# A change to a kernel

A Trainium2 kernel in raw Bass. Each change is traced through the code before it is run; then its result is given, and at the end why.

## The inputs

The reference program's inputs, by name, type and shape:

~~~text
L0_attn_x: float32 [2, 1024, 256]
L0_attn_norm_w: float32 [256]
L0_attn_norm_b: float32 [256]
L0_attn_x_proj_w: float32 [256, 256]
L0_attn_dt_proj_w: float32 [256, 128]
L0_attn_dt_proj_b: float32 [256]
L0_attn_A_log: float32 [256, 64]
L0_attn_D_param: float32 [256]
L0_attn_out_proj_w: float32 [256, 256]
L0_ffn_gate_w: float32 [64, 256]
L0_ffn_gate_bias: float32 [64]
L0_ffn_w_up_shared: float32 [256, 512]
L0_ffn_w_down_shared: float32 [512, 256]
L0_ffn_w1_experts: float32 [64, 256, 128]
L0_ffn_w2_experts: float32 [64, 128, 256]
~~~

## The kernel

This version passes the check below. Parts that the changes do not touch are left out, as marked.

~~~python
import numpy as np
import concourse.bass as bass
from concourse import mybir
from contextlib import ExitStack
P = 128
T = 2048
NBATCH = 2
L = T // NBATCH
D = 256
N = 64
RANK = 128
PERIOD = 64
EXPERTS, TOPK, GROUPS, TOPG = 64, 6, 8, 4
INTER, SHARED = 128, 512
SCALE = 2.5
EPS = 1e-5
BIG = 1e30
TT = T // P
BLK = 8
CH = D // BLK
PAIRS = CH // 2
SL = NBATCH * PAIRS
GRP = 8
PRE = 1
NPRE = PRE * SL
LATE = (BLK - 1) * SL + 7
COMB = 2
ON_PE = 4
EARLY = 16
MBUF = 3
NPAIR = 80
SLOTS = SL // 2 * (BLK - 1 - PRE)
REST = 14
FIRST = 2
DEFER = 0
NMT = 2 * NPAIR
NXT = NMT
DLEAD, GLEAD, ULEAD = 2, 4, 3
SUB = 4
NPK = 4
NGS = 4
GSLEAD = 8
YPART = {1: (0, 6), 3: (6, 11), 5: (11, 16)}
assert LATE == (BLK - 1) * SL + GSLEAD - 1 and NMT >= (T * TOPK + EXPERTS * (P - 1)) // P
PARTS = 3
ROWS = PARTS * 2 * SUB
RING = 18
def state_space_and_experts(nc, x, xprojT, dtT, vecs, A_l, outT, gateT, gbias, w_up, w_down, w_exp, out):
    f32, bf16 = mybir.dt.float32, mybir.dt.bfloat16
    i32, u32 = mybir.dt.int32, mybir.dt.uint32
    ALU, ACT, AX = mybir.AluOpType, mybir.ActivationFunctionType, mybir.AxisListType
    ctx = ExitStack()
    with ctx:
        def sb(name, shape, dt=f32):
            return ctx.enter_context(nc.sbuf_tensor(name, shape, dt))
        def sem(name):
            return ctx.enter_context(nc.semaphore(name))
        pk_d = nc.dram_tensor("pk_d", (NBATCH * D // (2 * SUB), P, 512), bf16, kind="Internal").ap()
        xg_d = nc.dram_tensor("xg_d", (NXT * P, D), f32, kind="Internal").ap()
        xs_d = nc.dram_tensor("xs_d", (T, D), f32, kind="Internal").ap()
        yg_d = nc.dram_tensor("yg_d", (NMT * P, D), f32, kind="Internal").ap()
        g_d = nc.dram_tensor("g_d", (D, NBATCH, L), f32, kind="Internal").ap()
        ys_d = nc.dram_tensor("ys_d", (D, NBATCH, L), f32, kind="Internal").ap()
        map_d = nc.dram_tensor("map_d", (2 * P, 1), u32, kind="Internal").ap()
        X = sb("X", [P, TT, D])
        XN = sb("XN", [P, TT, D])
        xnT = sb("xnT", [P, 2, T])
        vec = sb("vec", [P, 2, 4])
        wn = sb("wn", [P, TT, TOPK])
        slot = sb("slot", [P, TOPK, TT], i32)
        emap = sb("emap", [1, 2 * P], u32)
        ident = sb("ident", [P, P])
# ... lines 73 to 75 left out
        CB = sb("CB", [P, NBATCH, PERIOD, 32])
        H = sb("H", [P, 2 * GRP, L])
        U = sb("U", [P, 4, L])
        GS = sb("GS", [P, 2, L])
        PK = sb("PK", [P, NPK, 512], bf16)
        sel = sb("sel", [P, SUB, P], bf16)
        YS = sb("YS", [P, 2, P])
        XG = sb("XG", [P, MBUF, 2, D])
        WE = sb("WE", [P, MBUF, 2, 2 * INTER + D])
        W1 = WE[:, :, :, 0:2 * INTER].rearrange("p a u (k i) -> p a u k i", k=2)
        W2 = WE[:, :, :, 2 * INTER:]
        XT = sb("XT", [P, 2, 2, P])
        RL = sb("RL", [P, 2, P])
        AS = sb("AS", [P, 2, P])
        YO = sb("YO", [P, MBUF, 2, D])
        ps = ctx.enter_context(nc.psum_tensor("ps", [P, 8, 512], f32))
# ... lines 92 to 102 left out
        l_t = [H[:, 8, :], H[:, 10, :]]
        prt3 = [flat(GS[:, :, :]), flat(H[:, 11:13, :])]
        prt = [flat(H[:, 9:10, :]), YO[:, 0:2, :, :].rearrange("p m u d -> p (m u d)").bitcast(bf16)
               .rearrange("p (a t) -> p a t", t=L)]
        gslot = [X[:, 4 * n:4 * n + 4, :].rearrange("p a d -> p (a d)") for n in range(NGS)]
        wup = WE[:, 0, :, :]
        wdn = WE[:, 1, :, :].rearrange("p u (k m) -> p (u k) m", k=2)
        hid = [WE[:, 2, 0, :], WE[:, 2, 1, :], XG[:, 0, :, :].rearrange("p u d -> p (u d)"),
               XG[:, 1, :, :].rearrange("p u d -> p (u d)")]
        scaled = [XT[:, u, k, :] for u in range(2) for k in range(2)] + [RL[:, 0, :], RL[:, 1, :], AS[:, 0, :], AS[:, 1, :]]
        wo = sb("wo", [P, 2, D])
        dwo = sb("dwo", [P, 2, D])
        yT = X[:, :, :].rearrange("p a d -> p (a d)").rearrange("p (h b t) -> p h b t", h=2, b=NBATCH)
        sc = U[:, 2, :]
        scb = U[:, 0, :]
        ra = U[:, 1, :]
        rb = H[:, 7, :]
        OH = [H[:, 8 + k // 2, k % 2 * 512:(k % 2 + 1) * 512].bitcast(bf16) for k in range(TOPK)]
        pos = H[:, 11, :]
# ... lines 122 to 144 left out
        x_again = sem("x_again")
# ... lines 146 to 213 left out
        comb = sem("comb")
        scaled_ident = sem("scaled_ident")
        rows_summed = sem("rows_summed")
# ... lines 217 to 227 left out
        s_mo = [sem(f"moe_stored{b}") for b in range(MBUF)]
        s_y = [sem(f"y_{k}_loaded") for k in ("first_half", "second_half", "last_block", "last_groups")]
        s_g = [sem(f"rows_gathered{b}") for b in range(RING)]
        s_os = [sem(f"out_stored{b}") for b in range(2)]
        def row(n):
            n %= RING
            return WE[:, n // 4, n % 4 // 2, n % 2 * D:(n % 2 + 1) * D] if n < 12 else XG[:, (n - 12) // 2, n % 2, :]
        def at_least_0(value):
            return max(value, 0) if isinstance(value, int) else value
        def vector_tile(i):
            return i < NPRE or i >= LATE or i % 4 == 3
        def on_gpsimd(it, c):
            return not vector_tile(it * SL + c) if isinstance(it, int) else c % 4 != 3
        def by_gpsimd(it, c):
            if isinstance(it, int):
                return sum(not vector_tile(i) for i in range(it * SL + c))
            return (it - PRE) * (SL // 4 * 3) + c // 4 * 3 + min(c % 4, 3)
        def by_vector(it, c):
            if isinstance(it, int):
                return sum(vector_tile(i) for i in range(it * SL + c))
            return NPRE + (it - PRE) * (SL // 4) + c // 4
        def by_dma(it, c):
            if isinstance(it, int):
                return sum(not vector_tile(i) and i % 2 == 0 for i in range(it * SL + c))
            return (it - PRE) * (SL // 2) + (c + 1) // 2
        def by_act(it, c):
            if isinstance(it, int):
                return sum(not vector_tile(i) and i % 4 == 1 for i in range(it * SL + c))
            return (it - PRE) * (SL // 4) + (c + 2) // 4
        def dma_slot(c):
            return c // 2 % NGS
        def act_slot(c):
            return c // 4 % 2
        def g_rows_dma(it, c):
            return on_gpsimd(it, c) and c % 2 == 0
        def g_copy_act(it, c):
            return on_gpsimd(it, c) and c % 4 == 1
        def two_g(it, c):
            return isinstance(it, int) and (it * SL + c < NPRE or it * SL + c >= LATE)
        def half_g(it, c):
            return not two_g(it, c) and not on_gpsimd(it, c)
        def a_tile(c):
            return ps[:, 2 * (c % 2):2 * (c % 2) + 2, :].rearrange("p a c -> p (a c)")
        def copy_step(i, k):
            return {(NPRE + 1, 0): 28, (NPRE + 1, 1): 29, (NPRE + 5, 0): 30}.get((i, k), i - 8 + 2 * k)
        def copies(it, s):
            n = it * SL + s if isinstance(it, int) else 3 * SL + s
            return [(k, i - n + s) for i in range(n, n + 10) for k in range(2)
                    if NPRE <= i < LATE and i % 4 == 1 and copy_step(i, k) == n]
        def beyond(it, c):
            return isinstance(it, int) and it * SL + c >= BLK * SL
        PAIR_SLOT = [n for n in range(FIRST, SLOTS - 2) if (n - FIRST) % REST != REST - 1][:NPAIR]
        assert len(PAIR_SLOT) == NPAIR
        def pair_in(n):
            return PAIR_SLOT.index(n) if n in PAIR_SLOT else None
        def pairs_until(n):
            return sum(a <= n for a in PAIR_SLOT)
        def rows_in(s):
            return [((s - COMB) // 2, ON_PE // 2 * (s % 2) + k) for k in range(ON_PE // 2)] if COMB <= s < COMB + 2 * TT else []
        def sums(t):
            return ps[:, 6, 0:D]
        def added(t, k):
            return 3 * t + k - ON_PE + 1
        block = ctx.enter_context(nc.Block())
        JOBS = ([(kind, 2 * g + h, who) for g in range(4) for kind, who in (("xn2T", "dve"), ("xnT", "act")) for h in range(2)]
                + [("dpre", q, "act") for q in range(3)] + [("dt", q, "dve") for q in range(2)]
                + [("dpre", 3, "act")] + [("dt", q, "dve") for q in range(2, 4)]
                + [("logit", q, "act") for q in range(2)] + [("B", q, "act") for q in range(4)]
                + [("C", q, "dve") for q in range(2)]
                + [("prefix", q, "act") for q in range(4)] + [("dt", q, "dve") for q in range(4, 8)])
        JN = {(k, q): n for n, (k, q, _) in enumerate(JOBS)}
        def bank_user(n):
            return n - 8 if n < 36 else n - 4
        def job_bank(n):
            return n % 8 if n < 36 else n - 36
        assert JN["prefix", 0] == 32 and JN["dt", 4] == 36 and [job_bank(JN["B", q]) for q in (2, 3)] == [4, 5]
        SH_FIRST, SH_LAST = 12, 24
        def shared_bank(step):
            return 4 + step % 2 if step < SH_LAST else 6
        def evac_no(n):
            return sum(1 for _, _, c in JOBS[:n + 1] if c == JOBS[n][2])
        @block.sync
        def _(sp):
# ... lines 311 to 325 left out
            def store_zeros(first, last):
                for c in range(first, last):
                    sp.dma_start(zr[:, 8 * c:8 * c + 8, :], zeros).then_inc(zeros_stored, 16)
# ... lines 329 to 334 left out
            def load_rates(block_no, b):
                sp.dma_start(Acur[:, b, :], Aneg[:, bass.ds(block_no * PAIRS, PAIRS)]).then_inc(s_acur[b], 16)
            def load_sub(block_no, q):
                sub = q // (PAIRS // SUB) * (D // (2 * SUB)) + q % (PAIRS // SUB)
                sp.dma_start(PK[:, q % NPK, :],
                             pk_d[bass.ds(block_no * (PAIRS // SUB) + sub, 1)].rearrange("s (c r) t -> (s r) c t", r=16))\
                    .then_inc(s_pk[q % NPK], 16)
            def load_g(block_no, c):
                b, pair = c // PAIRS % NBATCH, c % PAIRS
                for d2 in (1, 0):
                    sp.dma_start(gslot[dma_slot(c)][d2 * N:(d2 + 1) * N, :],
                                 g_d[bass.ds(block_no * CH + 2 * pair + d2, 1), b, :].broadcast_to((N, L)))\
                        .then_inc(s_gs[dma_slot(c)], 16)
# ... lines 348 to 384 left out
            def load_inputs(p):
                sp.dma_start(XG[:, p % MBUF, :, :],
                             xg_d[p * 2 * P:(p + 1) * 2 * P, :].rearrange("(u p) d -> p u d", p=P))\
                    .then_inc(s_mx[p % MBUF], 16)
            def experts_of(p):
                return [sp.value_load(emap[0:1, bass.ds(p * 2 + u, 1)], min_val=0, max_val=EXPERTS - 1)
                        for u in range(2)]
            def load_weights(es, p):
                for u in range(2):
                    sp.dma_start(WE[:, p % MBUF, u, :],
                                 w_exp[bass.ds(es[u], 1)].rearrange("e p n -> (e p) n")).then_inc(s_we[p % MBUF], 16)
            def store_group(F, blk, s):
                par = s // GRP % 2
                sp.wait_ge(y_evac, F + 1)
                b, half = (s // PAIRS), (s // GRP) % 2
                for d2 in range(2):
                    dst = ys_d.rearrange("(k w g q) b (r c) -> k w b q r g c", k=BLK, w=2, q=2, r=PERIOD)
                    dst = dst[bass.ds(blk, 1), half, b, d2].rearrange("k r g c -> (k r) g c")
                    src = YS[d2:P - 1 + d2:2, par, :].rearrange("r (g c) -> r g c", g=GRP)
                    sp.dma_start(dst, src).then_inc(s_ys[par], 16)
            def body(it, moe):
                for s in range(SL):
                    if it == 0 and s == 20:
                        sp.wait_ge(sh_copied, TT)
                        sp.dma_start(xs_d.rearrange("(k p) d -> p k d", p=P), X[:, :, :]).then_inc(xs_stored, 16)
                    if it == BLK - 2 and s == 0:
                        sp.dma_start(XN[:, :, :], xs_d.rearrange("(k p) d -> p k d", p=P)).then_inc(x_again, 16)
                    if it == PRE and s == 2 * FIRST - 4:
                        sp.wait_ge(scattered, 16 * TT * TOPK)
                        for p in range(MBUF):
                            load_inputs(p)
                            load_weights(experts_of(p), p)
                    if s % PAIRS == 0:
                        if not beyond(it, s + PAIRS):
                            sp.wait_ge(scan_done, it * SL + s)
                            load_rates(it + s // PAIRS, 1 - s // PAIRS)
                    if s % SUB == 0:
                        q = s // SUB + NPK - 1
                        if not beyond(it, q * SUB):
                            sp.wait_ge(dt_bcast, it * SL + (q - NPK + 1) * SUB + 1)
                            load_sub(it + q // (SL // SUB), q % (SL // SUB))
                    c = s + GSLEAD
                    if not beyond(it, c) and g_rows_dma(it, c):
                        n = by_gpsimd(it, c - 2 * NGS)
                        sp.wait_ge(xs_stored, 16)
                        if not isinstance(n, int) or it * SL + c - 2 * NGS >= NPRE:
                            sp.wait_ge(u_pool, n + 3)
                        load_g(it + c // SL, c % SL)
                    if s % GRP == GRP - 1:
                        F = it * 4 + s // GRP - 1
                        if not (isinstance(F, int) and F < 0):
                            ps_, pblk = ((s - GRP), it) if s >= GRP else (s - GRP + SL, it - 1)
                            store_group(F, pblk, ps_)
                    if it == BLK - 1 and s == 2 * GRP - 1:
                        sp.wait_ge(u_pool, by_gpsimd(BLK, 0) + 2)
                        for par in range(2):
                            sp.wait_ge(s_ys[par], 32 * ((BLK - 1) * 2))
                        sp.dma_start(yT[:, 0, :, :], ys_d[0:P, :, :]).then_inc(s_y[0], 16)
                        sp.dma_start(yT[0:P - CH, 1, :, :], ys_d[P:D - CH, :, :]).then_inc(s_y[1], 16)
                    if it == BLK - 1 and s == 26:
                        for par in range(2):
                            sp.wait_ge(s_ys[par], 32 * (BLK * 2 - 1))
                        sp.dma_start(yT[P - CH:, 1, 0, :], ys_d[D - CH:D, 0, :]).then_inc(s_y[2], 16)
                    if moe and s % 2 == 1:
                        n = (it - PRE) * (SL // 2) + s // 2
                        done, taken = pair_in(n - 2), pair_in(n)
                        if done is not None and done + MBUF < NPAIR:
                            es = experts_of(done + MBUF)
                            sp.wait_ge(moe_L2, done + 2)
                            load_weights(es, done + MBUF)
                        if taken is not None and taken + MBUF < NPAIR:
                            sp.wait_ge(moe_T, taken + 1)
                            load_inputs(taken + MBUF)
                        if done is not None:
                            sp.wait_ge(moe_out, done + 3)
                            sp.dma_start(yg_d[done * 2 * P:(done + 1) * 2 * P, :].rearrange("(u p) d -> p u d", p=P),
                                         YO[:, done % MBUF, :, :]).then_inc(s_mo[done % MBUF], 16)
            for it in range(PRE):
                body(it, False)
# ... lines 464 to 471 left out
            for k in range(TT):
                sp.wait_ge(out_ready, k + 1)
                sp.dma_start(out[k * P:(k + 1) * P, :], XN[:, k, :]).then_inc(s_os[k % 2], 16)
            for par in range(2):
                sp.wait_ge(s_os[par], 16 * TT // 2)
            for par in range(MBUF):
                sp.wait_ge(s_mo[par], 16 + 16 * len(range(par, NPAIR, MBUF)))
                sp.wait_ge(s_mx[par], 16 * len(range(par, NPAIR, MBUF)))
                sp.wait_ge(s_we[par], 32 * len(range(par, NPAIR, MBUF)))
        @block.gpsimd
        def _(pool):
            nc.gpsimd.memset(CB[:, :, :, :], 0.0).then_inc(zero_set, 1)
            nc.gpsimd.memset(ident[:, :], 0.0).then_inc(pchain, 1)
            nc.gpsimd.memset(sel[:, :, :], 0.0).then_inc(pchain, 1)
            pool.wait_ge(pchain, 1)
            nc.gpsimd.affine_select(out=ident[:, :], in_=ident[:, :], compare_op=ALU.not_equal, fill=1.0,
                                    base=0, pattern=[[-1, P]], channel_multiplier=1).then_inc(consts, 1)
# ... lines 489 to 494 left out
            for par in range(MBUF):
                nc.gpsimd.memset(YS[:, 0, 3 + par:4 + par], 0.0).then_inc(s_mo[par], 16)
            nc.gpsimd.iota(iota_e, pattern=[[1, EXPERTS]], base=0, channel_multiplier=0,
                           allow_small_or_imprecise_dtypes=True).then_inc(consts, 1)
            nc.gpsimd.iota(pid, pattern=[[P, 2]], base=0, channel_multiplier=1,
                           allow_small_or_imprecise_dtypes=True).then_inc(consts, 1)
            pool.wait_ge(pchain, 4)
            tv = tri.rearrange("p (g h) -> p g h", g=GROUPS)
            nc.gpsimd.affine_select(out=tv, in_=tv, compare_op=ALU.is_gt, fill=0.0, base=0,
                                    pattern=[[1, GROUPS], [-1, GROUPS]], channel_multiplier=0)\
                .then_inc(consts, 1)
            nc.gpsimd.affine_select(out=ltri, in_=ltri, compare_op=ALU.is_gt, fill=0.0, base=0,
                                    pattern=[[1, P]], channel_multiplier=-1).then_inc(consts, 1)
            pool.wait_ge(consts, 6)
            for a in range(PARTS):
                for g in range(4):
                    pool.wait_ge(sel_ready, 4 * a + g)
                    v = sel[32 * g:32 * g + 32, :, :].rearrange("p j (h n) -> p j h n", h=2)
                    nc.gpsimd.affine_select(out=v, in_=v, compare_op=ALU.not_equal, fill=1.0, base=-2 * SUB * a,
                                            pattern=[[-2, SUB], [-1, 2], [0, N]], channel_multiplier=1)\
                        .then_inc(sel_ready, 1)
            pool.wait_ge(sel_ready, 4 * PARTS)
            def scatter(n):
                k, t = n // TT, n % TT
                pool.indirect_dma_start(xg_d, bass.IndirectOffsetOnAxis(ap=slot[:, k, t:t + 1].bitcast(u32), axis=0),
                                        XN[:, t, :], None).then_inc(scattered, 16)
            def body(it):
                for s in range(SL):
                    c = s + GLEAD
                    if not beyond(it, c) and on_gpsimd(it, c):
                        rows = gslot[dma_slot(c)] if g_rows_dma(it, c) else GS[:, act_slot(c), :]
                        if g_rows_dma(it, c):
                            pool.wait_ge(s_gs[dma_slot(c)], (by_dma(it, c) - dma_slot(c)) * 32 // NGS + 32)
                        else:
                            pool.wait_ge(g_copied, 2 * by_act(it, c) + 2)
                        pool.wait_ge(scan_done, it * SL + c - 3)
                        b = c // PAIRS % NBATCH
                        nc.gpsimd.tensor_tensor(U[:, c % 4, :], rows, B2[:, b * L:(b + 1) * L],
                                                ALU.mult).then_inc(u_pool, 1)
                    i = it * SL + c - NPRE
                    if 0 <= i < 4 * (DEFER // 3) and i % 4 != 2:
                        scatter(TT * TOPK - DEFER + i // 4 * 3 + min(i % 4, 2))
                    n = it * SL + c - (LATE - EARLY)
                    if n == 0:
                        for par in range(MBUF):
                            pool.wait_ge(s_mo[par], 16 + 16 * len(range(par, NPAIR, MBUF)))
                    if 0 <= n < EARLY:
                        gather(n)
            def gather(n):
                t, k = n // TOPK, n % TOPK
                if t >= 3 and k < ON_PE:
                    pool.wait_ge(rows_summed, t - 2)
                elif t >= 3:
                    pool.wait_ge(comb, added(t - 3, k))
                pool.indirect_dma_start(row(n), None, yg_d,
                                        bass.IndirectOffsetOnAxis(ap=slot[:, k, t:t + 1].bitcast(u32), axis=0))\
                    .then_inc(s_g[n % RING], 16)
            def weight(k):
                pool.wait_ge(oh_ready, TOPK)
                if k >= 2:
                    pool.wait_ge(wn_summed, k - 1)
                nc.gpsimd.tensor_tensor(weighted[k % 2], OH[k], sc, ALU.mult).then_inc(oh_sc, 1)
            for k in range(TOPK):
                weight(k)
            pool.wait_ge(slots_ready, 1)
            pool.wait_ge(zeros_stored, 16 * (NXT // 8 + 4))
            for n in range(TT * TOPK - DEFER):
                scatter(n)
# ... lines 563 to 570 left out
        def _(act):
            act.wait_ge(stats_ready, 1)
            nc.scalar.activation(rstd[:, :, :], rtmp[:, :, :], ACT.Sqrt).then_inc(sqrt_ready, 1)
            for t in range(TT):
                act.wait_ge(xn_ready, t + 1)
                nc.scalar.activation(XN2[:, t, :], XN[:, t, :], ACT.Copy, scale=rstd[:, 1, t:t + 1]).then_inc(xn2_ready, 1)
            for q in range(8):
                act.wait_ge(job_done, JN["xnT", q] + 1)
# ... lines 579 to 581 left out
            for q in range(4):
                n = JN["dpre", q]
                act.wait_ge(job_done, n + 1)
                nc.scalar.copy(dpre[:, 512 * q:512 * q + 512], ps[:, job_bank(n), :]).then_inc(act_evac, 1)
            def log_of_one_plus(q):
                act.wait_ge(exp_ready, q + 1)
                if q >= 2:
                    act.wait_ge(g_stored, 16 * 2)
                nc.scalar.activation(l_t[q % 2], e_t[q], ACT.Ln, bias=1.0).then_inc(ln_ready, 1)
            def exp_of(q):
                act.wait_ge(z_ready, q + 1)
                nc.scalar.activation(e_t[q], e_t[q], ACT.Exp).then_inc(exp_ready, 1)
            def first_part(q, kind):
                act.wait_ge(g_done if kind else dt_done, q + 1)
                if q >= 2:
                    act.wait_ge(parts_stored, 16 * 12)
                nc.scalar.copy(prt3[q % 2][:, 2 * kind, :], upper(l_t[q % 2] if kind else z_t[q]))\
                    .then_inc(first_g if kind else first_t, 1)
            def second_part(q, kind):
                act.wait_ge(rest_g if kind else rest_t, q + 1)
                nc.scalar.copy(prt3[q % 2][:, 2 * kind + 1, :], upper(u_t[q % 2] if kind else e_t[q]))\
                    .then_inc(second_g if kind else second_t, 1)
# ... lines 604 to 622 left out
            for q in range(4):
                n = JN["B", q]
                act.wait_ge(job_done, n + 1)
                nc.scalar.copy(B2[:, 512 * q:512 * q + 512], ps[:, job_bank(n), :]).then_inc(act_evac, 1)
            act.wait_ge(wend_in, 16)
            for h in range(2):
                nc.scalar.activation(dwo[:, h, :], wo[:, h, :], ACT.Copy, scale=vec[:, h, 3:4]).then_inc(dwo_ready, 1)
            def shared_steps(first, last):
                for s in range(first, last):
# ... lines 632 to 639 left out
                    else:
                        t = 4 * q + i - 4
                        act.wait_ge(sh_mm, t + 1)
                        nc.scalar.copy(X[:, t, :], bank[:, 0:D]).then_inc(sh_copied, 1)
            shared_steps(0, SH_FIRST)
            for q in range(4):
                n = JN["prefix", q]
                act.wait_ge(job_done, n + 1)
                dst = pos if q < 2 else tot
                nc.scalar.copy(dst[:, 512 * (q % 2):512 * (q % 2) + 512], ps[:, job_bank(n), :]).then_inc(act_evac, 1)
            shared_steps(SH_FIRST, 20)
            exp_of(2)
# ... lines 652 to 666 left out
            def decay(it, c):
                b, pair = c // PAIRS % NBATCH, c % PAIRS
                if pair == 0:
                    act.wait_ge(s_acur[b], (it + c // SL + 1) * 16)
                act.wait_ge(dt_bcast, it * SL + c + 1)
                nc.scalar.activation(a_tile(c), a_tile(c), ACT.Exp, scale=Acur[:, b, pair:pair + 1]).then_inc(a_ready, 1)
            def turn(h, b, first, last):
                yv = yT[:, h, b, :].rearrange("p (r c) -> p c r", r=PERIOD)[:, first:last, :]
                zv = xnT[:, h, b * L:(b + 1) * L].rearrange("p (c r) -> p c r", r=PERIOD)[:, first:last, :]
                nc.scalar.copy(zv, yv).then_inc(y_turned, 1)
            def scale_ident(m):
                t, k = m // ON_PE, m % ON_PE
                if m == 0:
                    act.wait_ge(consts, 1)
                    act.wait_ge(slots_ready, 1)
                if t >= 2:
                    act.wait_ge(rows_summed, t - 1)
                nc.scalar.activation(scaled[m % len(scaled)], ident[:, :], ACT.Copy, scale=wn[:, t, k:k + 1])\
                    .then_inc(scaled_ident, 1)
            def evac_group(F, par):
                if isinstance(F, int) and F < 0:
                    return
                act.wait_ge(y_filled, F + 1)
                act.wait_ge(s_ys[par], at_least_0((F - par) * 16))
                nc.scalar.copy(YS[:, par, :], ps[:, 7, 0:P]).then_inc(y_evac, 1)
            def body(it, moe):
                for s in range(SL):
                    if not beyond(it, s + DLEAD):
                        decay(it, s + DLEAD)
                    if it == 0 and s % 2 == 1 and SH_LAST + s // 2 < 2 * TT:
                        shared_steps(SH_LAST + s // 2, SH_LAST + s // 2 + 1)
                    i = s // 2
                    n = (it - PRE) * (SL // 2) + i
                    done, middle, taken = ((pair_in(n - k) if moe and s % 2 == 0 else None) for k in (2, 1, 0))
                    if done is not None:
                        outputs(done)
                    if middle is not None:
                        m = middle + 1
                        act.wait_ge(moe_L1, m)
                        nc.scalar.activation(RL[:, :, :], ps[:, 4, 0:2 * P].rearrange("p (u t) -> p u t", u=2), ACT.Relu)\
                            .then_inc(moe_relu, 1)
                        act.wait_ge(moe_relu, m)
                        act.wait_ge(moe_L2, m)
                        nc.scalar.activation(AS[:, :, :], RL[:, :, :], ACT.Square).then_inc(moe_sq, 1)
                    if taken is not None:
                        act.wait_ge(moe_T, taken + 1)
                        nc.scalar.copy(XT[:, :, :, :].rearrange("p u k t -> p (u k t)"), ps[:, 6, :]).then_inc(moe_xT, 1)
                    for k, c in copies(it, s):
                        act.wait_ge(ga_bcast, 2 * by_act(it, c) + k + 1)
                        if k == 0 and not (isinstance(it, int) and it * SL + c - 8 < NPRE):
                            act.wait_ge(u_pool, by_gpsimd(it, c - 8) + 3)
                        nc.scalar.copy(GS[:, act_slot(c), 512 * k:512 * k + 512], ps[:, 5, :]).then_inc(g_copied, 1)
                    if it == BLK - 1 and s in (20, 21):
                        if s == 20:
                            act.wait_ge(s_y[0], 16)
                        turn(0, s - 20, 0, PERIOD // 4)
                    if it == BLK - 1 and s == SL - 1:
                        act.wait_ge(s_y[1], 16)
                        act.wait_ge(s_y[2], 16)
                        turn(1, 0, 0, PERIOD // 4)
                    if it == BLK - 1:
                        for t, k in rows_in(s + 1):
                            scale_ident(t * ON_PE + k)
                    if s % GRP == 5:
                        evac_group(it * 4 + s // GRP - 1, (s // GRP - 1) % 2)
            def outputs(p):
                act.wait_ge(moe_L2, p + 2)
                act.wait_ge(s_mo[p % MBUF], p // MBUF * 16 + 16)
                nc.scalar.copy(YO[:, p % MBUF, :, :].rearrange("p u d -> p (u d)"), ps[:, 6, :]).then_inc(moe_out, 1)
            for c in range(DLEAD):
                decay(0, c)
            for it in range(PRE):
                body(it, False)
            for it in range(PRE, BLK - 1):
                body(it, True)
            body(BLK - 1, False)
            for t, k in rows_in(SL + 1):
                scale_ident(t * ON_PE + k)
            evac_group(BLK * 4 - 1, 1)
            act.wait_ge(s_y[3], 32)
            for c in (0, 8):
                turn(1, 1, c, c + 8)
        @block.vector
        def _(dve):
            count = [0]
            def link(ins):
                count[0] += 1
                ins.then_inc(chain, 1)
                dve.wait_ge(chain, count[0])
            V = nc.vector
# ... lines 757 to 767 left out
            link(V.tensor_tensor(nwt[:, 0, :], nwt[:, 0, :], mv[:, :, 1], ALU.mult))
            V.tensor_scalar(rtmp[:, 1, :], nwt[:, 0, :], EPS, None, ALU.add).then_inc(stats_ready, 1)
            dve.wait_ge(sqrt_ready, 1)
            link(V.reciprocal(rstd[:, :, :], rstd[:, :, :]))
# ... lines 772 to 775 left out
            for k in range(TT):
                V.tensor_scalar(XN[:, k, :], X[:, k, :], mv[:, k, 0:1], rstd[:, 0, k:k + 1],
                                ALU.subtract, ALU.mult).then_inc(xn_ready, 1)
            dve.wait_ge(w_in, 80)
            for q in range(8):
# ... lines 781 to 783 left out
                V.tensor_scalar(xn2T[:, h, 512 * g4:512 * g4 + 512], ps[:, job_bank(n), :], vec[:, h, 0:1], vec[:, h, 1:2],
                                ALU.mult, ALU.add).then_inc(dve_evac, 1)
            def steps_of_two(h):
                two = (2 * h, 2 * h + 1)
                for q in two:
# ... lines 789 to 796 left out
                    dve.wait_ge(dve_evac, evac_no(n))
                    V.scalar_tensor_tensor(e_t[q], z_t[q], -1.0, z_t[q], ALU.mult, ALU.min).then_inc(z_ready, 1)
                for q in two:
                    b = q % 2
# ... lines 801 to 811 left out
                for q in two:
                    b = q % 2
                    V.tensor_tensor(l_t[b], z_t[q], xn2T[:, h, b * L:(b + 1) * L], ALU.mult).then_inc(g_done, 1)
                for q in two:
                    V.tensor_tensor(e_t[q], z_t[q], upper(z_t[q]), ALU.subtract).then_inc(rest_t, 1)
# ... lines 817 to 842 left out
            dve.wait_ge(a_exp, 1)
            V.tensor_scalar(Aneg[:, 0:P], Aneg[:, 0:P], -1.0, None, ALU.mult).then_inc(aneg_ready, 1)
            V.memset(Aneg[:, P:], 0.0).then_inc(aneg_ready, 1)
            bc8 = lambda a: a.unsqueeze(2).broadcast_to((P, P, 8))
# ... lines 847 to 883 left out
            for k in range(TOPK):
                dve.wait_ge(oh_sc, k + 1)
                V.tensor_reduce(wn[:, :, k], t64(weighted[k % 2]), AX.X, ALU.add).then_inc(wn_summed, 1)
            dve.wait_ge(wn_summed, TOPK)
            wsum = small[:, 640:656]
            link(V.tensor_reduce(wsum, wn[:, :, :], AX.X, ALU.add))
# ... lines 890 to 918 left out
            def summed(k, src):
                return V.tensor_reduce(rc[:, 256 + 16 * k:272 + 16 * k], t64(src), AX.X, ALU.add)
# ... lines 921 to 936 left out
            def product(it, c, k):
                b = c // PAIRS % NBATCH
                if two_g(it, c):
                    dve.wait_ge(g_bcast, 2 * by_vector(it, c) + 2)
                    V.tensor_tensor(U[:, c % 4, :].rearrange("p (a c) -> p a c", a=2), ps[:, 4:6, :],
                                    B2[:, b * L:(b + 1) * L].rearrange("p (a c) -> p a c", a=2), ALU.mult)\
                        .then_inc(g_used, 2)
                else:
                    dve.wait_ge(g_bcast, 2 * by_vector(it, c) + k + 1)
                    V.tensor_tensor(U[:, c % 4, 512 * k:512 * k + 512], ps[:, 4, :],
                                    B2[:, b * L + 512 * k:b * L + 512 * k + 512], ALU.mult).then_inc(g_used, 1)
            def scan(it, s):
                i = it * SL + s
# ... lines 950 to 961 left out
                V.tensor_tensor_scan(H[:, (s // GRP % 2) * GRP + s % GRP, :],
                                     a_tile(s), U[:, s % 4, :], 0.0, ALU.mult, ALU.add).then_inc(scan_done, 1)
            def body(it, moe):
                for s in range(SL):
                    scan(it, s)
                    if not beyond(it, s + 1) and half_g(it, s + 1):
                        product(it, s + 1, 1)
                    if not beyond(it, s + ULEAD) and not on_gpsimd(it, s + ULEAD):
                        product(it, s + ULEAD, 0)
                    if it == BLK - 1:
                        two_of_a_row_block(s)
            def combine(t, k):
                n = t * TOPK + k
                dve.wait_ge(s_g[n % RING], 16 * (n // RING + 1))
                if t == 0 and k == ON_PE:
                    dve.wait_ge(x_again, 16)
                else:
                    dve.wait_ge(comb, added(t, k) - 1)
                V.scalar_tensor_tensor(XN[:, t, :], row(n), wn[:, t, k:k + 1], XN[:, t, :], ALU.mult, ALU.add)\
                    .then_inc(comb, 1)
            def two_of_a_row_block(s):
                t = (s - COMB) // 2
                if COMB <= s < COMB + 2 * TT:
                    if t and s % 2 == 0:
                        add_sum(t - 1)
                    combine(t, ON_PE + s % 2)
            def add_sum(t):
                dve.wait_ge(rows_summed, t + 1)
                dve.wait_ge(comb, 3 * t + 2)
                V.tensor_tensor(XN[:, t, :], sums(t), XN[:, t, :], ALU.add).then_inc(comb, 1)
            for c in range(ULEAD):
                if c == 2:
                    dve.wait_ge(second_t, 3)
                product(0, c, 0)
            dve.wait_ge(first_t, 3)
            for it in range(PRE):
                body(it, False)
            for it in range(PRE, BLK - 1):
                body(it, True)
            body(BLK - 1, False)
            for s in (SL, SL + 1):
                two_of_a_row_block(s)
            add_sum(TT - 1)
            dve.wait_ge(comb, 3 * TT)
            for t in range(TT):
                dve.wait_ge(fin_mm, t + 1)
                V.tensor_tensor(XN[:, t, :], ps[:, t % 7, 0:D], XN[:, t, :], ALU.add)\
                    .then_inc(out_ready, 1)
        @block.tensor
        def _(pe):
            mm = nc.tensor.matmul
            def shared_step(s):
                q, i = s // 8, s % 8
# ... lines 1015 to 1042 left out
            for n, (kind, q, _) in enumerate(JOBS):
# ... lines 1044 to 1087 left out
                else:
                    if q == 0:
                        pe.wait_ge(oh_ready, TOPK)
                        pe.wait_ge(consts, 6)
                    for k in range(TOPK):
# ... lines 1093 to 1112 left out
            def parts_for(it, c):
                q = c // SUB
                pe.wait_ge(s_pk[q % NPK], (it * (SL // SUB // NPK) + q // NPK + 1) * 16)
            def spread(g, c, bank):
                return mm(ps[:, bank, :], sel[32 * g:32 * g + ROWS, c % SUB, :],
                          PK[32 * g:32 * g + ROWS, c // SUB % NPK, :], start=True, stop=True)
            def bcast_dt(it, c):
                parts_for(it, c)
                pe.wait_ge(scan_done, at_least_0(it * SL + c - 1))
                spread(0, c, 2 * (c % 2))
                spread(1, c, 2 * (c % 2) + 1).then_inc(dt_bcast, 1)
            def bcast_g(it, c, k):
                v = by_vector(it, c)
                parts_for(it, c)
                if two_g(it, c):
                    pe.wait_ge(g_used, 2 * v)
                    if it * SL + c >= LATE:
                        pe.wait_ge(moe_relu, NPAIR)
                        pe.wait_ge(g_copied, 2 * by_act(BLK, 0))
                    spread(2, c, 4)
# ... lines 1133 to 1136 left out
            def bcast_ga(it, c, k):
                a = by_act(it, c)
                parts_for(it, c)
                if isinstance(it, int) and it * SL + c == NPRE + 1:
                    pe.wait_ge(g_used, 2 * NPRE)
                if k or not isinstance(a, int) or a:
                    pe.wait_ge(g_copied, 2 * a + k)
                spread(2 + k, c, 5).then_inc(ga_bcast, 1)
            def body(it, moe):
                for s in range(SL):
                    i = s // 2
                    n = (it - PRE) * (SL // 2) + i
                    done, middle, taken = ((pair_in(n - k) if moe and s % 2 == 0 else None) for k in (2, 1, 0))
                    if not beyond(it, s + DLEAD):
                        bcast_dt(it, s + DLEAD)
                    for k, c in ((1, s + 2), (0, s + GLEAD)):
                        if not beyond(it, c) and half_g(it, c):
                            if moe and pairs_until(n - 1):
                                pe.wait_ge(moe_relu, pairs_until(n - 1))
                            elif isinstance(it, int) and it == BLK - 1:
                                pe.wait_ge(moe_relu, NPAIR)
                            bcast_g(it, c, k)
                    if s % 2 == 1:
                        for k, c in copies(it, s):
                            bcast_ga(it, c, k)
                    if done is not None:
                        second_layer(done, pairs_until(n - 1))
                    if middle is not None:
                        c = s + 3 - s % 4
                        pe.wait_ge(g_used, 2 * by_vector(it, c) + 1 + s % 4 // 2)
                        pe.wait_ge(moe_xT, middle + 1)
                        pe.wait_ge(s_we[middle % MBUF], middle // MBUF * 32 + 32)
                        for u in range(2):
                            for k in range(2):
                                ins = mm(ps[:, 4, u * P:(u + 1) * P], W1[:, middle % MBUF, u, k, :], XT[:, u, k, :],
                                         start=(k == 0), stop=(k == 1))
                        ins.then_inc(moe_L1, 1)
                    if taken is not None:
                        pe.wait_ge(s_mx[taken % MBUF], taken // MBUF * 16 + 16)
                        pe.wait_ge(moe_out, pairs_until(n - 2) + 2)
                        for k in range(4):
                            ins = nc.tensor.transpose(ps[:, 6, k * P:(k + 1) * P],
                                                      XG[:, taken % MBUF, k // 2, k % 2 * P:(k % 2 + 1) * P], ident[:, :])
                        ins.then_inc(moe_T, 1)
                    F = it * 4 + s // GRP - 1
                    if not (isinstance(F, int) and F < 0) and s % GRP in YPART:
                        y_rows(F, (s // GRP * GRP - GRP) % SL, *YPART[s % GRP])
                    if not beyond(it, s + GLEAD) and two_g(it, s + GLEAD):
                        bcast_g(it, s + GLEAD, 0)
                    if it == 0 and s % 2 == 0 and SH_LAST + s // 2 < 2 * TT:
                        shared_step(SH_LAST + s // 2)
                    if it == BLK - 1:
                        for t, k in rows_in(s):
                            add_row(t, k)
                    if s % 2 == 0:
                        for k, c in copies(it, s):
                            bcast_ga(it, c, k)
            def add_row(t, k):
                n = t * TOPK + k
                if n == 0:
                    pe.wait_ge(moe_out, NPAIR + 2)
                if t and k == 0:
                    pe.wait_ge(comb, 3 * t)
                pe.wait_ge(scaled_ident, t * ON_PE + k + 1)
                pe.wait_ge(s_g[n % RING], 16 * (n // RING + 1))
                ins = mm(sums(t), scaled[(t * ON_PE + k) % len(scaled)], row(n), start=(k == 0), stop=(k == ON_PE - 1))
                if k == ON_PE - 1:
                    ins.then_inc(rows_summed, 1)
            def second_layer(p, copied):
                pe.wait_ge(moe_sq, p + 1)
                pe.wait_ge(moe_xT, copied)
                for u in range(2):
                    ins = mm(ps[:, 6, u * D:(u + 1) * D], AS[:, u, :], W2[:, p % MBUF, u, :], start=True, stop=True)
                ins.then_inc(moe_L2, 1)
            pe.wait_ge(sel_ready, 12)
            bcast_g(0, 0, 0)
# ... lines 1213 to 1221 left out
            def project(t, h):
                return mm(ps[:, t % 7, 0:D], xnT[:, h, t * P:(t + 1) * P], wo[:, h, :], start=(h == 0), stop=(h == 1))
            for s in (SL, SL + 1):
                for t, k in rows_in(s):
                    add_row(t, k)
            y_rows(BLK * 4 - 1, SL - GRP, 0, 16)
            pe.wait_ge(g_used, 2 * by_vector(BLK, 0))
            pe.wait_ge(g_copied, 2 * by_act(BLK, 0))
            pe.wait_ge(moe_out, NPAIR + 2)
            pe.wait_ge(y_turned, 3)
            for t in range(TT // 2):
                pe.wait_ge(out_ready, at_least_0(t - 6))
                if t == 6:
                    pe.wait_ge(comb, 3 * TT)
                project(t, 0)
                project(t, 1).then_inc(fin_mm, 1)
            for t in range(TT // 2, TT - 1):
                pe.wait_ge(out_ready, t - 6)
                project(t, 0)
            for t in range(TT // 2, TT - 1):
                pe.wait_ge(y_turned, 4 + t // 12)
                project(t, 1).then_inc(fin_mm, 1)
            pe.wait_ge(out_ready, TT - 7)
            project(TT - 1, 0)
            project(TT - 1, 1).then_inc(fin_mm, 1)
def kernel(**inputs):
# ... lines 1248 to 1252 left out
    def rows(m):
        return m.reshape(2, P, -1).transpose(1, 0, 2)
# ... lines 1255 to 1270 left out
    args = [nc.dram_tensor(k, v.shape, mybir.dt.from_np(v.dtype), kind="ExternalInput").ap() for k, v in arrays.items()]
    args.append(nc.dram_tensor("out_dram", (T, D), mybir.dt.float32, kind="ExternalOutput").ap())
# ... lines 1273 to 1276 left out
~~~

## The check

Each version is built for the chip and then run in the instruction-level simulator with its race detector on. The run must end, and the outputs must be finite and agree with the reference within bounds. A version can fail by a data race, a semaphore race, a deadlock, NaN or inf, wrong values, a read of memory that it has not written, or a refusal by the build. The simulator fills memory that was never written with NaN and refuses most reads of bytes that still belong to an earlier tile.

## Change 1, to the kernel above

~~~diff
--- before.py
+++ after.py
@@ -25,7 +25,6 @@
 NPRE = PRE * SL
 LATE = (BLK - 1) * SL + 7
 COMB = 2
-ON_PE = 4
 EARLY = 16
 MBUF = 3
 NPAIR = 80
@@ -109,7 +108,8 @@
         wdn = WE[:, 1, :, :].rearrange("p u (k m) -> p (u k) m", k=2)
         hid = [WE[:, 2, 0, :], WE[:, 2, 1, :], XG[:, 0, :, :].rearrange("p u d -> p (u d)"),
                XG[:, 1, :, :].rearrange("p u d -> p (u d)")]
-        scaled = [XT[:, u, k, :] for u in range(2) for k in range(2)] + [RL[:, 0, :], RL[:, 1, :], AS[:, 0, :], AS[:, 1, :]]
+        scaled = [XT[:, u, k, :] for u in range(2) for k in range(2)] + [RL[:, 0, :], RL[:, 1, :], AS[:, 0, :], AS[:, 1, :]]\
+            + [YO[:, 0, u, k * P:(k + 1) * P] for u in range(2) for k in range(2)]
         wo = sb("wo", [P, 2, D])
         dwo = sb("dwo", [P, 2, D])
         yT = X[:, :, :].rearrange("p a d -> p (a d)").rearrange("p (h b t) -> p h b t", h=2, b=NBATCH)
@@ -283,11 +283,12 @@
         def pairs_until(n):
             return sum(a <= n for a in PAIR_SLOT)
         def rows_in(s):
-            return [((s - COMB) // 2, ON_PE // 2 * (s % 2) + k) for k in range(ON_PE // 2)] if COMB <= s < COMB + 2 * TT else []
+            return [((s - COMB) // 2, TOPK // 2 * (s % 2) + k) for k in range(TOPK // 2)] if COMB <= s < COMB + 2 * TT else []
         def sums(t):
-            return ps[:, 6, 0:D]
-        def added(t, k):
-            return 3 * t + k - ON_PE + 1
+            return ps[:, 6, t % 2 * D:(t % 2 + 1) * D]
+        def rows_summed_in(s):
+            t = (s - COMB) // 2 - 1
+            return t if 0 <= t < TT and s % 2 == 0 else None
         block = ctx.enter_context(nc.Block())
         JOBS = ([(kind, 2 * g + h, who) for g in range(4) for kind, who in (("xn2T", "dve"), ("xnT", "act")) for h in range(2)]
                 + [("dpre", q, "act") for q in range(3)] + [("dt", q, "dve") for q in range(2)]
@@ -542,10 +543,8 @@
                         gather(n)
             def gather(n):
                 t, k = n // TOPK, n % TOPK
-                if t >= 3 and k < ON_PE:
+                if t >= 3:
                     pool.wait_ge(rows_summed, t - 2)
-                elif t >= 3:
-                    pool.wait_ge(comb, added(t - 3, k))
                 pool.indirect_dma_start(row(n), None, yg_d,
                                         bass.IndirectOffsetOnAxis(ap=slot[:, k, t:t + 1].bitcast(u32), axis=0))\
                     .then_inc(s_g[n % RING], 16)
@@ -675,14 +674,19 @@
                 zv = xnT[:, h, b * L:(b + 1) * L].rearrange("p (c r) -> p c r", r=PERIOD)[:, first:last, :]
                 nc.scalar.copy(zv, yv).then_inc(y_turned, 1)
             def scale_ident(m):
-                t, k = m // ON_PE, m % ON_PE
+                t, k = m // TOPK, m % TOPK
                 if m == 0:
                     act.wait_ge(consts, 1)
                     act.wait_ge(slots_ready, 1)
+                if m == 8:
+                    act.wait_ge(s_mo[0], 16 + 16 * len(range(0, NPAIR, MBUF)))
                 if t >= 2:
                     act.wait_ge(rows_summed, t - 1)
                 nc.scalar.activation(scaled[m % len(scaled)], ident[:, :], ACT.Copy, scale=wn[:, t, k:k + 1])\
                     .then_inc(scaled_ident, 1)
+            def keep_sum(t):
+                act.wait_ge(rows_summed, t + 1)
+                nc.scalar.copy(XN[:, t, :], sums(t)).then_inc(comb, 1)
             def evac_group(F, par):
                 if isinstance(F, int) and F < 0:
                     return
@@ -726,7 +730,9 @@
                         turn(1, 0, 0, PERIOD // 4)
                     if it == BLK - 1:
                         for t, k in rows_in(s + 1):
-                            scale_ident(t * ON_PE + k)
+                            scale_ident(t * TOPK + k)
+                        if rows_summed_in(s) is not None:
+                            keep_sum(rows_summed_in(s))
                     if s % GRP == 5:
                         evac_group(it * 4 + s // GRP - 1, (s // GRP - 1) % 2)
             def outputs(p):
@@ -741,8 +747,10 @@
                 body(it, True)
             body(BLK - 1, False)
             for t, k in rows_in(SL + 1):
-                scale_ident(t * ON_PE + k)
+                scale_ident(t * TOPK + k)
+            keep_sum(TT - 2)
             evac_group(BLK * 4 - 1, 1)
+            keep_sum(TT - 1)
             act.wait_ge(s_y[3], 32)
             for c in (0, 8):
                 turn(1, 1, c, c + 8)
@@ -968,27 +976,6 @@
                         product(it, s + 1, 1)
                     if not beyond(it, s + ULEAD) and not on_gpsimd(it, s + ULEAD):
                         product(it, s + ULEAD, 0)
-                    if it == BLK - 1:
-                        two_of_a_row_block(s)
-            def combine(t, k):
-                n = t * TOPK + k
-                dve.wait_ge(s_g[n % RING], 16 * (n // RING + 1))
-                if t == 0 and k == ON_PE:
-                    dve.wait_ge(x_again, 16)
-                else:
-                    dve.wait_ge(comb, added(t, k) - 1)
-                V.scalar_tensor_tensor(XN[:, t, :], row(n), wn[:, t, k:k + 1], XN[:, t, :], ALU.mult, ALU.add)\
-                    .then_inc(comb, 1)
-            def two_of_a_row_block(s):
-                t = (s - COMB) // 2
-                if COMB <= s < COMB + 2 * TT:
-                    if t and s % 2 == 0:
-                        add_sum(t - 1)
-                    combine(t, ON_PE + s % 2)
-            def add_sum(t):
-                dve.wait_ge(rows_summed, t + 1)
-                dve.wait_ge(comb, 3 * t + 2)
-                V.tensor_tensor(XN[:, t, :], sums(t), XN[:, t, :], ALU.add).then_inc(comb, 1)
             for c in range(ULEAD):
                 if c == 2:
                     dve.wait_ge(second_t, 3)
@@ -999,10 +986,7 @@
             for it in range(PRE, BLK - 1):
                 body(it, True)
             body(BLK - 1, False)
-            for s in (SL, SL + 1):
-                two_of_a_row_block(s)
-            add_sum(TT - 1)
-            dve.wait_ge(comb, 3 * TT)
+            dve.wait_ge(comb, TT)
             for t in range(TT):
                 dve.wait_ge(fin_mm, t + 1)
                 V.tensor_tensor(XN[:, t, :], ps[:, t % 7, 0:D], XN[:, t, :], ALU.add)\
@@ -1195,12 +1179,15 @@
                 n = t * TOPK + k
                 if n == 0:
                     pe.wait_ge(moe_out, NPAIR + 2)
-                if t and k == 0:
-                    pe.wait_ge(comb, 3 * t)
-                pe.wait_ge(scaled_ident, t * ON_PE + k + 1)
+                    pe.wait_ge(x_again, 16)
+                if k == 0:
+                    if t >= 2:
+                        pe.wait_ge(comb, t - 1)
+                    mm(sums(t), ident[:, :], XN[:, t, :], start=True, stop=False)
+                pe.wait_ge(scaled_ident, n + 1)
                 pe.wait_ge(s_g[n % RING], 16 * (n // RING + 1))
-                ins = mm(sums(t), scaled[(t * ON_PE + k) % len(scaled)], row(n), start=(k == 0), stop=(k == ON_PE - 1))
-                if k == ON_PE - 1:
+                ins = mm(sums(t), scaled[n % len(scaled)], row(n), start=False, stop=(k == TOPK - 1))
+                if k == TOPK - 1:
                     ins.then_inc(rows_summed, 1)
             def second_layer(p, copied):
                 pe.wait_ge(moe_sq, p + 1)
@@ -1232,7 +1219,7 @@
             for t in range(TT // 2):
                 pe.wait_ge(out_ready, at_least_0(t - 6))
                 if t == 6:
-                    pe.wait_ge(comb, 3 * TT)
+                    pe.wait_ge(comb, TT)
                 project(t, 0)
                 project(t, 1).then_inc(fin_mm, 1)
             for t in range(TT // 2, TT - 1):
~~~

### Trace

1. The diff, hunk by hunk.
- `ON_PE` goes. All six gathered rows of a row block now go through the tensor engine.
- `scaled` grows from 8 to 12 tiles. The four new ones are [P, P] pieces of `YO[:, 0, u, ...]`.
- `rows_in` yields three rows a step. `sums(t)` becomes `ps[:, 6, t % 2 * D:(t % 2 + 1) * D]`. `added` goes and `rows_summed_in` arrives.
- `gather` waits only on `rows_summed` for t >= 3.
- `scale_ident` counts by `TOPK` and gains a wait on `s_mo[0]` at m == 8. The new `keep_sum` copies `sums(t)` to `XN[:, t, :]` on the scalar engine and increments `comb`.
- The scalar body and tail call `keep_sum`.
- `combine`, `two_of_a_row_block` and `add_sum` leave the vector engine, and its last wait on `comb` becomes `comb >= TT`.
- `add_row` starts each group with an identity matmul of `XN[:, t, :]`, after `x_again` and, for t >= 2, `comb >= t - 1`.
- The wait before `project(6, ...)` becomes `comb >= TT`.

2. Row counts. SL = 2 * 16 = 32, COMB = 2, TT = 16. At s = 2, `rows_in` gives t = 0, k = 0..2; at s = 3, k = 3..5. At s = 16 it gives t = 7, k = 0..2. At s = 33 it gives t = 15, k = 3..5. Body steps end at 31, and both tails cover the rest: the tensor engine runs s = 32 and 33, and the scalar engine, one step ahead, runs `rows_in(SL + 1)`. Every m from 0 to 95 is scaled and every n is added once.

3. The `scaled` tiles. Slot m % 12 holds the same k of block t - 2. `act.wait_ge(rows_summed, t - 1)` means block t - 2 is finished, so reuse is ordered. Who else may hold `YO[:, 0]` at m = 8? The stores of pairs 0, 3, ..., 78 read it, 27 of them. The wait is 16 + 16 * 27 = 448, which includes the initial memset's 16, so all stores have landed. The scalar engine's own writes of YO precede those stores through `moe_out`. Each piece is 128 fp32 columns, a legal stationary operand. This closes.

4. The gather ring. Row n reuses the place of n - 18, block t - 3. `rows_summed >= t - 2` is the completion of that block's last matmul. The vector engine no longer reads `row(n)`, so the removed `comb` wait had no other reader to protect.

5. XN. The first `add_row` waits on `x_again >= 16`, the whole reload, before reading `XN[:, 0, :]`. `keep_sum(t)` overwrites `XN[:, t, :]` only after `rows_summed >= t + 1`, whose matmul follows the identity matmul in tensor-engine order. The last additions wait for `comb >= 16`, one increment per block, all from the scalar engine. No old increment of `comb` remains in the printed code, so the counts agree.

6. Can the new waits form a cycle? `keep_sum(t)` is reached at scalar step s = 2t + 4 and needs tensor step 2t + 3. That needs `scale_ident` for k = 3..5, issued at scalar step 2t + 2. Tensor step 2t + 3 also runs `bcast_dt` for tile 2t + 5, needing scans through 2t + 3, whose decay is issued at scalar step 2t + 1. At the end the scalar order is `keep_sum(14)`, `evac_group(31)`, `keep_sum(15)`. The tensor engine needs only `comb >= 14` for t = 15, given by `keep_sum(13)` at step 30; it then adds block 15 and runs `y_rows`. The body of `y_rows` is left out, but no cycle shows in the printed lines.

7. Accumulation flags. The identity matmul has `start=True` and the six rows `start=False`. The Trainium skill's PSUM page states that the first matmul of a group clears the bits of the whole 2 KiB bank on the quadrants written, not the data. Does starting block t + 1 spoil block t in the other half? Block t has its last matmul issued before, and matmuls complete in program order, so nothing accumulates onto it later. The sums stay right in value: XN plus the six weighted rows.

8. Who reads bank 6 while it is written? The two halves are columns 0..255 and 256..511: 512 fp32, exactly one 2 KiB bank. The tensor engine writes `mm(sums(t), ident[:, :], XN[:, t, :], start=True, stop=False)` after only `pe.wait_ge(comb, t - 1)`, that is, after `keep_sum(t - 2)`. The removed `pe.wait_ge(comb, 3 * t)` had held it until block t - 1 was read out.
Take t = 1: there is no `comb` wait at all. At scalar step 4, `keep_sum(0)` needs `rows_summed >= 1`, set by `add_row(0, 5)` at tensor step 3. Tensor step 4 starts `sums(1)`. A middle trip, t = 8, waits for `comb >= 7`, which leaves `keep_sum(7)` open.

9. Does another wait order these two? At t = 8 the row adds need `scaled_ident >= 49..51`, issued at scalar step 17, before `keep_sum(7)` at step 18. Before them `bcast_dt` for tile 20 waits for scans through 18, whose decay was issued at scalar step 16. Neither proves the copy finished.
The last trip leaves least room for doubt. `add_row(14, 5)` is the end of tensor step 31. The tail then issues the identity matmul of `sums(15)`, with `comb >= 14` already reachable from `keep_sum(13)`. `keep_sum(14)` starts on `rows_summed >= 15`, raised by that same `add_row(14, 5)`. The scalar read of columns 0..255 and the tensor write of columns 256..511 are released together, on all 128 partitions.

10. Are disjoint columns enough? The Trainium skill's PSUM page says they are not: two engines on one bank and quadrant at once collide even at disjoint columns, and the ordering has to be by bank. The code's `project` fits this, since it uses a separate bank `t % 7` for each 256-column tile and waits on `out_ready` before reuse.

11. The final projection. `project(6, 0)` writes bank 6 after `comb >= 16`, so every `keep_sum` has ended. Banks 0 to 5 are not touched by the sums.

12. Weighing. Values, counts, ring reuse and progress close on printed waits. The PSUM bank conflict does not: the read of `sums(t - 1)` and the write of `sums(t)` share bank 6 with no order, from t = 1 to t = 15. It should be reported as a data race if the detector judges PSUM by bank; the remaining chance of a pass is that it compares only bytes. The forecast is a data race, first possible at `keep_sum(0)` against the start of `sums(1)`.

Verdict before the run: it fails with a data race (chance of passing: 23 in 100).

### Result

The version failed with a data race.

~~~text
PsumBankConflict: PSUM bank conflict (core 0): Activation READ(ps) and the earlier PE WRITE(ps) both use PSUM bank 6, partitions 0-31, and nothing orders them: the earlier instruction is PE instruction #3602 and engine Activation is only synchronized with PE instructions through #3597.
Prior Instruction I-13772 :  PE Matmult wait:S[rows_gathered7]>=16 out=[dt.float32@ps_set+3328:[[4096, 128], [1, 256]]] in=[dt.float32@WE_set+1792:[[3072, 128], [1, 256]], dt.float32@AS_set+128:[[256, 128], [1, 128]]] start_tensor_calc=False stop_tensor_calc=False tile_size=(128, 128) tile_position=(0, 0) 
Current Instruction I-6549 : ACT TensorCopy wait:S[rows_summed]>=1 out=[dt.float32@XN_set:[[4096, 128], [1, 256]]] in=[dt.float32@ps_set+3072:[[4096, 128], [1, 256]]]  update:S[comb]++1
~~~

## Trying a fix

Steps 8 to 10 found this. The earlier PE write, `ps+3328`, is `sums(1)` with row 7; the Activation read, `ps+3072`, is `keep_sum(0)`; both use bank 6. Bank-wide ordering requires `comb >= t`; banks 0 to 5 and 7 have users, so no second bank is free.

~~~diff
--- before.py
+++ after.py
@@ -1182,6 +1182,6 @@
                     pe.wait_ge(x_again, 16)
                 if k == 0:
-                    if t >= 2:
-                        pe.wait_ge(comb, t - 1)
+                    if t:
+                        pe.wait_ge(comb, t)
                     mm(sums(t), ident[:, :], XN[:, t, :], start=True, stop=False)
                 pe.wait_ge(scaled_ident, n + 1)
~~~

Every group from t = 1 now starts after `keep_sum(t - 1)` has left bank 6. That copy belongs to scalar step 2t + 2 and needs sums from tensor step 2t + 1, plus a decay whose broadcast precedes `add_row`. At the tail, `keep_sum(14)` comes before `evac_group`, so block 15 can start. No `copies` step falls in the last trip. What remains is a wait in left-out lines or a second race around the enlarged `scaled` list. Chance of passing: 88 in 100.

The patched version passed the check.

The run confirms that block t can wait for `keep_sum(t - 1)` without a deadlock and that no second fault shows; the patched version was not run on a chip. The patch cures the fault: the readout now ends before the next group writes bank 6. It gives up that overlap, so the two halves in `sums` no longer serve a purpose. The six rows on the tensor engine and the twelve `scaled` tiles stay.

## Why change 1 failed

The Trainium skill's PSUM page and the message both set order by bank and quadrant, not by bytes. Before the change, `pe.wait_ge(comb, 3 * t)` held PE until `add_sum(t - 1)` had read the sum.

A chip would be harmed if the accesses overlap: the page measured a collision error on trn2 for a TensorE write against a ScalarE read even at disjoint columns, with mostly wrong data for colliding readers.

The trace in hindsight. Steps 8 and 10 decided it: step 8 found the missing order and step 10 gave the by-bank rule. Step 12 named the pair that the detector reported, though the write it caught is a later matmul of that block, not its start.

Recounted, these hold: 27 stores and 448 in step 3, scalar step 2t + 4 in step 6, `scaled_ident` 49 to 51 in step 9, and t = 1 to t = 15 in step 12.

The result settles step 12's doubt whether the detector compares bytes or banks. Step 6 could not check the left-out body of `y_rows`; the patched version ends in the simulator with its stricter `comb` wait, which bears out progress for that order.

To carry over. When a change splits one PSUM bank into two halves to overlap a matmul group with the readout of the previous one, check that a wait still puts the readout before the next group's first write, because disjoint columns of one bank and quadrant still conflict.
